# A change to a kernel

A Trainium2 kernel in Tile. Each change is traced through the code before it is run; then its result is given, and at the end why.

## The inputs

From the reference program:

~~~python
kernel_name = 'mk_seq_postln_d1_jaxref_r2_72dee5'
_drawn_inputs = setup_inputs
def setup_inputs(seed: int=0):
    np.random.seed(seed)
    _w = jnp.asarray
    def _L0_attn_setup():
        import jax, jax.numpy as jnp
        import numpy as np
        D_MODEL = 512
        NUM_HEADS = 16
        B, S = (1, 2048)
        key = jax.random.key(seed)
        kx, kq, kk, kv, ko = jax.random.split(key, 5)
        std = (1.0 / D_MODEL) ** 0.5
        def trunc(k):
            return std * jax.random.truncated_normal(k, -3.0, 3.0, (D_MODEL, D_MODEL), dtype=jnp.float32)
        return {'x': jax.random.normal(kx, (B, S, D_MODEL), dtype=jnp.float32), 'W_Q': trunc(kq), 'W_K': trunc(kk), 'W_V': trunc(kv), 'W_O': trunc(ko)}
    _L0_attn_in = _L0_attn_setup()
    def _L0_ffn_setup():
        import jax, jax.numpy as jnp
        import numpy as np
        B, S, D, E = (2, 1024, 512, 8)
        key = jax.random.key(seed)
        ks = jax.random.split(key, 5)
        x = jax.random.normal(ks[0], (B, S, D), dtype=jnp.float32)
        router_w = jax.random.normal(ks[1], (E, D), dtype=jnp.float32) * 0.02
        router_b = jnp.zeros((E,), dtype=jnp.float32)
        expert_w = jax.random.normal(ks[2], (E, D, D), dtype=jnp.float32) * 0.02
        expert_b = jnp.zeros((E, D), dtype=jnp.float32)
        return {'x': x, 'router_w': router_w, 'router_b': router_b, 'expert_w': expert_w, 'expert_b': expert_b}
    _L0_ffn_in = _L0_ffn_setup()
    _d = {'L0_attn_x': _L0_attn_in['x'], 'L0_attn_W_Q': _L0_attn_in['W_Q'], 'L0_attn_W_K': _L0_attn_in['W_K'], 'L0_attn_W_V': _L0_attn_in['W_V'], 'L0_attn_W_O': _L0_attn_in['W_O'], 'L0_ffn_router_w': _L0_ffn_in['router_w'], 'L0_ffn_router_b': _L0_ffn_in['router_b'], 'L0_ffn_expert_w': _L0_ffn_in['expert_w'], 'L0_ffn_expert_b': _L0_ffn_in['expert_b']}
    _x0 = _d['L0_attn_x']
    _d['L0_attn_x'] = jax.random.normal(jax.random.fold_in(jax.random.key(seed), 1), (8, 1024, 512), dtype=_x0.dtype)
    del _x0
    return _d
def setup_inputs(seed=0):
    import zlib
    import numpy as np
    out = dict(_drawn_inputs(seed))
    spreads = {'L0_ffn_router_b': (0.0, 0.1), 'L0_ffn_expert_b': (0.0, 0.347)}
    factors = {}
    for name, (base, spread) in spreads.items():
        noise = np.random.default_rng([zlib.crc32(name.encode()), seed]).standard_normal(out[name].shape)
        drawn = base * np.exp(spread * noise) if base else spread * noise
        out[name] = jnp.asarray(drawn.astype(out[name].dtype))
    for name, factor in factors.items():
        out[name] = (out[name] * factor).astype(out[name].dtype)
    return out
~~~

## The kernel

This version passes the check below. Parts that the changes do not touch are left out, as marked.

~~~python
import math
from contextlib import ExitStack
import concourse.bass as bass
import concourse.tile as tile
from concourse import mybir
from concourse._compat import with_exitstack
from concourse.masks import make_identity
F32 = mybir.dt.float32
BF16 = mybir.dt.bfloat16
I32 = mybir.dt.int32
AF = mybir.ActivationFunctionType
ALU = mybir.AluOpType
AX = mybir.AxisListType
PSUM = bass.MemoryType.PSUM
DRAM = bass.MemoryType.DRAM
P = 128
HD = 32
# ... lines 18 to 24 stand in the diff
    B, S, D = x.shape
    E = rwT.shape[1]
    NH = D // HD
    NK = D // P
    HG = P // HD
    NQT = S // P
    TT = B * NQT
    T0 = TT - LATE * NQT
    EARLY = -(-(T0 * P - E * (P - 1)) // P)
    LEFT = T0 - EARLY
    T1 = LATE * NQT + LEFT
    TOKS = (T0, T1)
    NTILE = (EARLY, (T1 * P + E * (P - 1)) // P)
    SLOTS = (T0, NTILE[1])
    NTOK = B * S
    scale = 1.0 / math.sqrt(HD)
    const = ctx.enter_context(tc.tile_pool(name="const", bufs=1))
    dram = ctx.enter_context(tc.tile_pool(name="dram", bufs=1, space=DRAM))
# ... lines 43 to 45 left out
    def bank(name):
        return ps_1.tile([P, 512], F32, tag="bank", name=name)
    ident = const.tile([P, P], F32, name="ident")
    make_identity(nc, ident)
    ident_b = const.tile([P, P], BF16, name="ident_b")
    make_identity(nc, ident_b)
    before = const.tile([P, P], F32, name="before")
    nc.gpsimd.memset(before, 1.0)
    nc.gpsimd.affine_select(
        out=before, in_=before, compare_op=ALU.is_gt, fill=0.0, base=0,
        pattern=[[1, P]], channel_multiplier=-1,
    )
    ones = const.tile([P, P], F32, name="ones")
    nc.gpsimd.memset(ones, 1.0)
    eps = const.tile([P, 1], F32, name="eps")
    nc.gpsimd.memset(eps, EPS)
    rev_i = const.tile([P, E], I32, name="rev_i")
    nc.gpsimd.iota(rev_i, pattern=[[-1, E]], base=E, channel_multiplier=0)
    rev = const.tile([P, E], F32, name="rev")
    nc.vector.tensor_copy(rev, rev_i)
    first_i = const.tile([P, max(NTILE)], I32, name="first_i")
# ... lines 67 to 81 stand in the diff
    nc.scalar.dma_start(out=rb_sb, in_=rb.to_broadcast([P, E]))
# ... lines 83 to 93 stand in the diff
    def tile3(name, shape, dt=F32):
        return route_p.tile(shape, dt, tag=name, name=name)
    def route(s):
        v = {}
        nt, own = TOKS[s], (T0, LATE * NQT)[s]
# ... lines 99 to 106 stand in the diff
            v["pr"] = pr = at("r_a")[:, :own]
            nc.vector.tensor_tensor(pr, lg, top.unsqueeze(2).to_broadcast(sho), ALU.subtract)
            nc.scalar.activation(pr, pr, AF.Exp)
        def records_of_tokens():
            top, pr = v["top"], v["pr"]
            den = tile3("r_den", [P, T0])[:, :own]
# ... lines 113 to 134 stand in the diff
            n = nt * E
            ps = bank(f"{name}_ps_{s}")
            nc.tensor.matmul(
                ps[:, :n], lhsT=which, rhs=v["hot"].rearrange("p t e -> p (t e)"), start=True, stop=True
            )
            v[name] = at(f"r_{name}")
            nc.vector.tensor_copy(v[name].rearrange("p t e -> p (t e)"), ps[:, :n])
        def running_sum(step, src, dst):
            src, dst = v[src], at(dst)
            nc.vector.tensor_copy(dst[:, :step, :], src[:, :step, :])
            nc.vector.tensor_tensor(dst[:, step:, :], src[:, step:, :], src[:, : nt - step, :], ALU.add)
            v["src"] = dst
        steps, src = [], "each"
        for i in range(math.ceil(math.log2(nt))):
            steps.append(lambda step=2**i, src=src, dst=("r_a", "r_b")[i % 2]: running_sum(step, src, dst))
            src = "src"
        def less(name, a):
            b = tile3(name, [P, E])
# ... lines 153 to 155 left out
        def sum_up(a):
            for e in range(1, E):
                nc.vector.tensor_tensor(a[:, e : e + 1], a[:, e : e + 1], a[:, e - 1 : e], ALU.add)
        def ends():
            cnt_i = tile3("r_cnt_i", [P, E], I32)
            nc.vector.tensor_scalar_add(cnt_i, v["src"][:, nt - 1, :], float(P - 1 if s else 0))
            nc.vector.tensor_scalar(
                cnt_i, cnt_i, 7, 7, ALU.logical_shift_right, ALU.logical_shift_left
            )
            v["end"] = end = tile3(f"r_end{s}", [P, E])
            nc.vector.tensor_copy(end, cnt_i)
            sum_up(end)
            if not s:
                nc.vector.tensor_scalar_min(end, end, float(EARLY * P))
            v["base"] = less("r_base", end)
        def left_over():
            v["full"] = full = tile3("r_full", [P, E])
            nc.vector.tensor_tensor(full, v["end"], v["base"], ALU.subtract)
            past = tile3("r_past", [P, E])
            nc.vector.tensor_tensor(past, v["src"][:, nt - 1, :], full, ALU.subtract)
            sum_up(past)
            v["skip"] = skip = less("r_skip", past)
            nc.vector.tensor_tensor(skip, skip, v["end"], ALU.subtract)
            nc.vector.tensor_scalar_add(skip, skip, float(EARLY * P))
        def place():
            pos = v["src"]
            nc.vector.tensor_tensor(pos, pos, v["each"], ALU.subtract)
            nc.vector.tensor_tensor(pos, pos, v["rank"], ALU.add)
        def place_left_over():
            pos, over = v["src"], v["each"]
            nc.vector.tensor_tensor(over, pos, v["full"].unsqueeze(1).to_broadcast(sh), ALU.is_ge)
            nc.vector.tensor_tensor(over, over, v["skip"].unsqueeze(1).to_broadcast(sh), ALU.mult)
            nc.vector.tensor_tensor(pos, pos, over, ALU.add)
        def slot_of_each():
            pos = v["src"]
            nc.vector.tensor_tensor(pos, pos, v["base"].unsqueeze(1).to_broadcast(sh), ALU.add)
# ... lines 192 to 211 stand in the diff
            )
            ex = tile3("r_ex", [P, max(NTILE)])[:, : NTILE[s]]
# ... lines 214 to 239 stand in the diff
        def __init__(self, raw):
            self.raw = raw
            self.got, self.turned, self.y, self.normed = {}, {}, {}, {}
            self.todo = [(s, j) for s in range(2) for j in range(NTILE[s])]
        def prepare(self, st):
            pool = lambda name, bufs: st.enter_context(tc.tile_pool(name=name, bufs=bufs))
            self.fp, bp = pool("ffn", 4), pool("bias", 1)
            eb_sb = bp.tile([E, D], F32, name="eb_sb")
            nc.sync.dma_start(out=eb_sb, in_=eb.rearrange("a (e o) -> (a e) o", e=E))
            eb_parts = bp.tile([E, 3, D], BF16, name="eb_parts")
            self.bias = bp.tile([3, E, D], BF16, name="bias")
            self.ones = bp.tile([3, P], BF16, name="bias_ones")
            nc.vector.memset(self.ones, 1.0)
            for i in range(3):
                nc.vector.tensor_copy(eb_parts[:, i], eb_sb)
                if i < 2:
                    nc.vector.tensor_tensor(eb_sb, eb_sb, eb_parts[:, i], ALU.subtract)
# ... lines 257 to 268 left out
        def fetch(self, i):
# ... lines 270 to 272 left out
            if i % 2 == 0:
                self.pair = self.raw.tile([P, 2, D], F32, tag="raw", name=f"g_{s}_{j}")
            g = self.pair[:, i % 2]
            nc.gpsimd.indirect_dma_start(
                out=g,
                out_offset=None,
                in_=x1[: NTOK if s else T0 * P, :],
                in_offset=bass.IndirectOffsetOnAxis(ap=gat[s][:, j : j + 1], axis=0),
                bounds_check=(NTOK if s else T0 * P) - 1,
                oob_is_err=True,
            )
            e = nc.values_load(
# ... lines 285 to 288 left out
                skip_runtime_bounds_check_because="a count of at most E, cut to E - 1",
            )
            self.got[s, j] = g, e
        def turn(self, s, j):
            g, _ = self.got[s, j]
            t_ps = bank(f"gT_ps_{s}_{j}")
            for k in range(NK):
                nc.tensor.transpose(t_ps[:, k * P : (k + 1) * P], g[:, k * P : (k + 1) * P], ident)
            gT = self.fp.tile([P, NK, P], F32, tag="gT", name=f"gT_{s}_{j}")
            nc.scalar.copy(gT.rearrange("p k t -> p (k t)"), t_ps)
            self.turned[s, j] = gT
        def times(self, s, j):
            _, e = self.got[s, j]
            gT = self.turned.pop((s, j))
            self.y[s, j] = y_ps = ps_s.tile([P, 2, 512], F32, tag="s", name=f"y_{s}_{j}")[:, 0]
            nc.tensor.matmul(
                y_ps, lhsT=self.ones, rhs=self.bias[:, bass.ds(e, 1), :].rearrange("p a o -> p (a o)"),
                start=True, stop=False,
            )
            for k in range(NK):
                nc.tensor.matmul(
                    y_ps, lhsT=gT[:, k, :],
                    rhs=big[:, bass.ds(e, 1), k, :].rearrange("p a o -> p (a o)"),
                    start=False, stop=(k == NK - 1),
# ... lines 313 to 319 stand in the diff
            nc.vector.bn_aggr(mv, stats)
            rstd = self.fp.tile([P, 1], F32, tag="rstd", name=f"yrstd_{s}_{j}")
            nc.scalar.activation(rstd, mv[:, 1:2], AF.Sqrt, bias=eps)
            self.normed[s, j] = h, mv, rstd
        def store(self, s, j):
            h, mv, rstd = self.normed.pop((s, j))
            nc.vector.reciprocal(rstd, rstd)
            nc.vector.tensor_scalar(h, h, mv[:, 0:1], rstd, ALU.subtract, ALU.mult)
            nc.gpsimd.indirect_dma_start(
                out=out,
                out_offset=bass.IndirectOffsetOnAxis(ap=sca[s][:, j : j + 1], axis=0),
                in_=h,
                in_offset=None,
                bounds_check=NTOK - 1,
                oob_is_err=False,
            )
    def attention():
        with ExitStack() as st:
# ... lines 338 to 344 left out
            NG = NH // HG
            NC = S // 512
            NP = B * NG
            HALF = NQT // 2
# ... lines 349 to 354 left out
            ones_b = const.tile([P, P], BF16, name="ones_b")
            nc.gpsimd.memset(ones_b, 1.0)
            wide_mask = const.tile([P, 640], BF16, name="wide_mask")
            nc.gpsimd.memset(wide_mask, 0.0)
            nc.gpsimd.affine_select(
                out=wide_mask[:, 512:], in_=wide_mask[:, 512:], compare_op=ALU.is_ge, fill=-MASKED,
                base=0, pattern=[[-1, P]], channel_multiplier=1,
            )
            parts = const.tile([P, NQT, HG, HD], BF16, name="parts")
            nc.gpsimd.memset(parts, 0.0)
            rwx = const.tile([P, NK, HD], F32, name="rwx")
            nc.gpsimd.memset(rwx, 0.0)
            rwc = const.tile([P, NK, HD], F32, name="rwc")
            nc.gpsimd.memset(rwc, 0.0)
            power = const.tile([P, HALF], F32, name="power")
            nc.gpsimd.memset(power, -0.5)
            fold = const.tile([P, E], F32, name="fold")
            nc.vector.tensor_tensor(fold, ident[:, 0:E], ident[:, HD : HD + E], ALU.add)
            for k in range(2, NK):
                nc.vector.tensor_tensor(fold, fold, ident[:, k * HD : k * HD + E], ALU.add)
# ... lines 375 to 379 left out
            def load_x(b, c, k0=0, k1=NK):
                xT_sb[b, c] = big[:, 3 + c]
                nc.sync.dma_start(
                    out=xT_sb[b, c][:, k0:k1],
                    in_=xT[b].rearrange("(k p) s -> p k s", p=P)[:, k0:k1, c * 512 : c * 512 + 512],
                )
            def halves(name, mm, after, get=bank):
                cell = {}
                def first():
                    cell["ps"] = get(name)
                    for k in range(NK // 2):
                        mm(cell["ps"], k)
                def second():
                    for k in range(NK // 2, NK):
                        mm(cell["ps"], k)
                    after(cell["ps"])
                return first, second
            def project_qk(n, c, name, get=bank):
                b, g = divmod(n, NG)
                dst = Q if name == "wq" else K
                if c == 0:
                    at = 2 * (name == "wk")
                    dst[n] = big[:, 5 + n % 3, at : at + 2, :].rearrange("p k t -> p (k t)")
                cols = slice(c * 512, c * 512 + 512)
                def mm(ps, k):
                    nc.tensor.matmul(
                        ps, lhsT=w_sb[name][:, k, g * P : (g + 1) * P], rhs=xT_sb[b, c][:, k, :],
                        start=(k == 0), stop=(k == NK - 1),
                    )
                def after(ps):
                    if name == "wq":
                        nc.vector.tensor_scalar_mul(dst[n][:, cols], ps, -scale)
                    else:
                        nc.vector.tensor_copy(dst[n][:, cols], ps)
                return halves(f"ps_{name}_{n}_{c}", mm, after, get)
            v_free = list(range(NQT + HALF))
            v_slot = {}
            def project_v(b, i):
                c, o = divmod(i * P, 512)
                def after(ps):
                    v_slot[b, i] = v_free.pop(0)
                    V[b, i] = vp.tile([P, D], F32, tag=f"V{v_slot[b, i]}", name=f"V_{b}_{i}")
                    nc.vector.tensor_copy(V[b, i], ps)
                return halves(
                    f"psv_{b}_{i}",
                    lambda ps, k: nc.tensor.matmul(
                        ps, lhsT=xT_sb[b, c][:, k, o : o + P], rhs=w_sb["wv"][:, k, :],
# ... lines 427 to 430 left out
            def part(qt, c0, c1, at=0, to=0):
                return qt, c0, c1, at, to + c0
            m_units = [[part(2, 0, 384), part(0, 0, 128, 384, 384)], [part(4, 0, 512)]]
            m_units += [[part(4, 512, 640), part(1, 0, 256, 128, 640)]]
            m_units += [[part(5, 0, 384)], [part(5, 384, 768)], [part(6, 0, 448)], [part(6, 448, 896)]]
            m_units += [[part(3, 0, 512)], [part(7, 0, 512)], [part(7, 512, 1024)]]
            assert S == 1024 and sum(c1 - c0 for us in m_units for _, c0, c1, _, _ in us) == P * 36
            NU = len(m_units)
            low, lowA, sums, raws = {}, {}, {}, {}
            rows_todo, rows_at, logged, split = [], {}, {}, {}
            def maxima(n, u):
                if u == 0:
                    low[n] = small.tile([P, NQT, HG], F32, tag="low", name=f"low_{n}")
                    lowA[n] = small.tile([P, NQT, HG], F32, tag="lowA", name=f"lowA_{n}")
                    sums[n] = small.tile([P, NQT, HG], F32, tag="sums", name=f"sums_{n}")
                tiles = [ps_s.tile([P, 2, 512], F32, tag="s", name=f"m_{n}_{u}_{pr}") for pr in range(2)]
                for qt, c0, c1, at, _ in m_units[u]:
                    for h in range(HG):
                        r = slice(h * HD, h * HD + HD)
                        nc.tensor.matmul(
                            tiles[h // 2][:, h % 2, at : at + c1 - c0], lhsT=Q[n][r, qt * P : (qt + 1) * P],
                            rhs=K[n][r, c0:c1], start=True, stop=True,
                        )
                for h in range(HG):
                    if m_units[u][0][1] == 0:
                        raws[n, h] = raw.tile([P, S], F32, tag="raw", name=f"raw_{n}_{u}_{h}")
                    for qt, c0, c1, at, to in m_units[u]:
                        w, last = c1 - c0, c1 == (qt + 1) * P
                        least = low[n] if last else lowA[n]
                        nc.vector.tensor_tensor_reduce(
                            out=raws[n, h][:, to : to + w], in0=tiles[h // 2][:, h % 2, at : at + w],
                            in1=wide_mask[:, 640 - w :] if last else wide_mask[:, :w],
                            scale=1.0, scalar=lowA[n][:, qt, h : h + 1] if c0 else -MASKED,
                            op0=ALU.add, op1=ALU.min, accum_out=least[:, qt, h : h + 1],
                        )
                        if last:
                            rows_todo.append((n, qt, h, raws[n, h], to - c0))
            credit = [0.0]
            def exp_sums(t):
                room = NRAW - (HG if m_units[(t + 1) % NU][0][1] == 0 else 0)
                credit[0] = min(credit[0], 0) + P * 36 * HG / NU
                while rows_todo:
# ... lines 473 to 475 left out
                    n, qt, h, a, to = rows_todo.pop(0)
# ... lines 477 to 482 left out
                    if (qt, h) == (NQT - 1, HG - 1):
                        nc.scalar.activation(sums[n], sums[n], AF.Ln)
                        logged[n] = t
            def split_maxima(n):
                t = sums[n]
                nc.vector.tensor_tensor(t, t, low[n], ALU.subtract)
                nc.vector.tensor_copy(parts[:, :, :, 0], t)
                for i in range(1, 3):
                    nc.vector.tensor_tensor(t, t, parts[:, :, :, i - 1], ALU.subtract)
                    nc.vector.tensor_copy(parts[:, :, :, i], t)
            def turn_maxima(n):
                assert split[n]
                t_ps = ps_1.tile([P, S], BF16, tag="bank", name=f"mT_ps_{n}")
                for qt in range(NQT):
                    nc.tensor.transpose(
                        t_ps[:, qt * P : (qt + 1) * P], parts[:, qt].rearrange("p h d -> p (h d)"), ident_b
                    )
                mT[n] = small.tile([P, S], BF16, tag="mT", bufs=2, name=f"mT_{n}")
                nc.vector.tensor_copy(mT[n], t_ps)
            s_units = [(0, (0,)), (0, (1,)), (0, (2, 3))]
            s_units += [(1, js) for js in ((0,), (6, 7), (1,), (5,), (2,), (3,), (4,))]
            assert len(s_units) == NU
            p_sb, acc = {}, {}
            def blocks(u):
                c, js = s_units[u]
                at = 0
                for j in js:
                    q0 = max(c * 512, j * P)
                    yield j, q0, c * 512 + 512 - q0, at
                    at += c * 512 + 512 - q0
            def exps(n, u):
                c, js = s_units[u]
                tiles = [ps_s.tile([P, 2, 512], F32, tag="s", name=f"s_{n}_{u}_{pr}") for pr in range(2)]
                for j, q0, w, at in blocks(u):
                    for h in range(HG):
                        r = slice(h * HD, h * HD + 3)
                        nc.tensor.matmul(
                            tiles[h // 2][:, h % 2, at : at + w], lhsT=ones_b[r, :], rhs=mT[n][r, q0 : q0 + w],
                            start=True, stop=False,
                        )
                    for h in range(HG):
                        r = slice(h * HD, h * HD + HD)
                        nc.tensor.matmul(
                            tiles[h // 2][:, h % 2, at : at + w], lhsT=K[n][r, j * P : (j + 1) * P],
                            rhs=Q[n][r, q0 : q0 + w], start=False, stop=True,
                        )
                wide = at + w
                for pr in range(2):
                    p = prob.tile([P, 2, 512], F32, tag="p", name=f"p_{n}_{u}_{pr}")
                    nc.scalar.activation(p[:, :, :wide], tiles[pr][:, :, :wide], AF.Exp, scale=-1.0)
                    for j, q0, w, at in blocks(u):
                        if j * P >= c * 512:
                            nc.gpsimd.affine_select(
                                out=p[:, :, at : at + P], in_=p[:, :, at : at + P], compare_op=ALU.is_ge,
                                fill=0.0, base=0, pattern=[[0, 2], [1, P]], channel_multiplier=-1,
                            )
                    p_sb[n, u, pr] = p
            def values(n, u):
                b, g = divmod(n, NG)
                c, js = s_units[u]
                first, last = u in (0, 3), u in (2, NU - 1)
                if first:
                    acc[n] = ps_v.tile([P, 512], F32, tag="pv", name=f"pv_{n}_{c}")
                ps = [p_sb.pop((n, u, pr)) for pr in range(2)]
                for j, q0, w, at in blocks(u):
                    for h in range(HG):
                        ch = (g * HG + h) * HD
                        nc.tensor.matmul(
                            acc[n][h * HD : h * HD + HD, 512 - w :], lhsT=V[b, j][:, ch : ch + HD],
                            rhs=ps[h // 2][:, h % 2, at : at + w], start=first, stop=last and j == js[-1],
                        )
                    if g == NG - 1 and c == NC - 1:
                        v_free.append(v_slot.pop((b, j)))
                if last:
                    if c == 0:
                        ctxT[n] = cp.tile([P, S], F32, tag="ctx", name=f"ctx_{n}")
                    nc.vector.tensor_copy(ctxT[n][:, c * 512 : c * 512 + 512], acc.pop(n))
            def fetch_h(b, qt):
                if (b, qt) not in H and qt < NQT:
                    H[b, qt] = hp.tile([P, D], F32, tag="h", name=f"h_{b}_{qt}")
                    nc.sync.dma_start(out=H[b, qt], in_=x[b, qt * P : (qt + 1) * P, :])
            rstd = {}
            later = []
            def output(b, qt, get=bank):
                def after(o_ps):
                    h = H[b, qt]
                    nc.vector.tensor_tensor(h, o_ps, h, ALU.add)
                    if qt == 0:
                        MV[b] = small.tile([P, NQT, 2], F32, tag="mv", name=f"mv_{b}")
                        rstd[b] = small.tile([P, NQT], F32, tag="rstd", name=f"rstd_{b}")
                    stats = small.tile([P, 6], F32, tag="stats", name=f"stats_{b}_{qt}")
                    nc.vector.bn_stats(stats, h)
                    nc.vector.bn_aggr(MV[b][:, qt, :], stats)
                    q0 = qt - HALF + 1
                    if q0 % HALF == 0:
                        r = rstd[b][:, q0 : qt + 1]
# ... lines 579 to 584 stand in the diff
                        ps, lhsT=ctxT[b * NG + k][:, qt * P : (qt + 1) * P], rhs=w_sb["wo"][:, k, :],
                        start=(k == 0), stop=(k == NK - 1),
                    ),
                    after, get,
                )
                def fetch_and_first():
                    fetch_h(b, qt)
                    fetch_h(b, qt + 1)
                    first()
                return fetch_and_first, second
            def normalize(b, qt):
                h, t = H.pop((b, qt)), b * NQT + qt
                nc.vector.tensor_scalar(
# ... lines 598 to 605 stand in the diff
                    nc.tensor.matmul(ps[:, :E], lhsT=ones, rhs=rw_sb[:, k, :], start=(k == 0), stop=(k == NK - 1))
                mean = small.tile([P, E], F32, tag="rw_mean", bufs=1, name="rw_mean_sb")
                nc.vector.tensor_scalar_mul(mean, ps[:, :E], 1.0 / D)
                for k in range(NK):
                    nc.vector.tensor_tensor(rwx[:, k, :E], rw_sb[:, k, :], mean, ALU.subtract)
            def router_of_ctx(k):
                cell = {}
                def turn():
                    t_ps = bank(f"woT_ps_{k}")
# ... lines 615 to 620 left out
                def times():
                    ps = bank(f"rwc_ps_{k}")
                    for o in range(NK):
                        nc.tensor.matmul(
                            ps[:, :E], lhsT=cell["t"][:, o * P : (o + 1) * P], rhs=rwx[:, o, :E],
                            start=(o == 0), stop=(o == NK - 1),
                        )
                    nc.vector.tensor_copy(rwc[:, k, :E], ps[:, :E])
                return [turn, times]
            L = {}
            def logits_x(b, c, get=bank):
                ps = get(f"lx_{b}_{c}")
                for k in range(NK):
                    nc.tensor.matmul(
                        ps[k * HD : (k + 1) * HD, :], lhsT=rwx[:, k, :], rhs=xT_sb[b, c][:, k, :],
                        start=True, stop=True,
                    )
                L[b, c] = work.tile([P, 512], F32, tag=f"l{c}", name=f"l_{b}_{c}")
                nc.vector.tensor_copy(L[b, c], ps)
            def logits_ctx(b, c, get=bank):
                ps = get(f"lc_{b}_{c}")
                for k in range(NK):
                    nc.tensor.matmul(
                        ps[k * HD : (k + 1) * HD, :], lhsT=rwc[:, k, :],
                        rhs=ctxT[b * NG + k][:, c * 512 : c * 512 + 512], start=True, stop=True,
                    )
                nc.vector.tensor_tensor(L[b, c], ps, L[b, c], ALU.add)
            def turn_logits(b, get=bank):
                ps = get(f"lt_{b}")
                for qt in range(NQT):
                    c, o = divmod(qt * P, 512)
                    nc.tensor.matmul(
                        ps[:, qt * E : (qt + 1) * E], lhsT=L[b, c][:, o : o + P], rhs=fold, start=True, stop=True
                    )
                nc.vector.tensor_copy(
                    logits[:, b * NQT : (b + 1) * NQT, :].rearrange("p t e -> p (t e)"), ps[:, : NQT * E]
                )
            def finish_logits(b):
                a, sh = logits[:, b * NQT : (b + 1) * NQT, :], [P, NQT, E]
                nc.vector.tensor_tensor(a, a, rstd[b].unsqueeze(2).to_broadcast(sh), ALU.mult)
                nc.vector.tensor_tensor(a, a, rb_sb.unsqueeze(1).to_broadcast(sh), ALU.add)
# ... lines 662 to 668 stand in the diff
                free_at[NP - 3 + i, NU - 1] = [5 + (NP - 3 + i) % 3]
            def maxima_at(t):
                if t < NP * NU:
                    maxima(*divmod(t, NU))
            def after_maxima(t):
                for n in [n for n in logged if logged[n] < t]:
                    del logged[n]
                    split_maxima(n)
                    split[n] = True
# ... lines 678 to 683 stand in the diff
                load_x(0, 0, k, k + 1)
                load_w("wq", wqT, k, k + 1)
            load_w("wk", wkT)
            load_x(0, 1)
            load_w("wv", wvT)
            load_w("wo", woT)
            for c in range(NC):
                for name in ("wq", "wk"):
                    run_all(project_qk(0, c, name, pair_bank))
            fill = [project_qk(1, c, name) for c in range(NC) for name in ("wq", "wk")]
            fill += [project_v(0, i) for i in range(NQT)]
            for t in range(LEAD):
                maxima_at(t)
                if fill:
                    run_all(fill.pop(0))
                exp_sums(t)
                after_maxima(t)
                if t == LEAD - 1:
                    center_router()
            turn_maxima(0)
            moe = experts(raw)
            for n in range(NP):
                b, g = divmod(n, NG)
                fill = []
                if n + 2 < NP:
                    fill += [project_qk(n + 2, c, name) for c in range(NC) for name in ("wq", "wk")]
                if g < 2:
                    if b:
                        fill += [output(b - 1, qt) for qt in range(g * HALF, (g + 1) * HALF)]
                    else:
                        fill += [router_of_ctx(k) for k in range(g * 2, g * 2 + 2)]
# ... lines 715 to 751 stand in the diff
                        moe.fetch(u - NU + AHEAD)
                    if (n, u) in free_at:
                        for i in free_at[n, u]:
                            load_expert(i)
                assert not fill or n == NP - 1
            values(NP - 1, NU - 1)
            st2.close()
            moe.prepare(st)
            for c in range(NC):
                logits_ctx(B - 1, c, pair_bank)
            moe.turn(*moe.todo[0])
            run_all(output(B - 1, HALF, pair_bank))
            assert not ewT_todo
            for i in range(len(moe.todo) + 1):
                qt = HALF + 1 + i
                if qt < NQT:
                    run_all(output(B - 1, qt, pair_bank))
                if qt == NQT:
                    turn_logits(B - 1, pair_bank)
                assert i + AHEAD != EARLY or not pieces
                moe.step(i)
                for _ in range(2 if i % 3 else 1):
                    if later or pieces:
                        (later or pieces).pop(0)()
    with tc.manual_schedule():
        attention()
def kernel(L0_attn_x, L0_attn_W_Q, L0_attn_W_K, L0_attn_W_V, L0_attn_W_O,
           L0_ffn_router_w, L0_ffn_router_b, L0_ffn_expert_w, L0_ffn_expert_b):
    import numpy as np
    import concourse.bacc as bacc
# ... lines 782 to 798 left out
    for name, a in arrays.items():
        a = np.ascontiguousarray(a)
        ins[f"in_{name}"] = a
        args.append(nc.dram_tensor(f"in_{name}", a.shape, mybir.dt.from_np(a.dtype), kind="ExternalInput").ap())
    b, s, d = x.shape
    args.append(nc.dram_tensor("out_0", (b * s, d), F32, kind="ExternalOutput").ap())
# ... lines 805 to 808 left out
~~~

## The check

Each version is built for the chip and then run in the instruction-level simulator with its race detector on. The run must end, and the outputs must be finite and agree with the reference within bounds. A version can fail by a data race, a semaphore race, a deadlock, NaN or inf, wrong values, a read of memory that it has not written, or a refusal by the build. The simulator fills memory that was never written with NaN and refuses most reads of bytes that still belong to an earlier tile. Tile gives a tile its slot at its first write; tiles of one tag take their slots in the order in which the code first writes them, while other ready work may be reordered; a deadlock over slots is found when the kernel is built.

## Change 1, to the kernel above

~~~diff
--- before.py
+++ after.py
@@ -18,7 +18,6 @@
 LATE = 2
 EPS = 1e-5
 MASKED = -1e30
-ROW = 128
 @with_exitstack
 def attn_moe_kernel(ctx: ExitStack, tc: tile.TileContext, x, xT, wqT, wkT, wvT, woT, rwT, rb, ewT, eb, out):
     nc = tc.nc
@@ -67,15 +66,13 @@
     nc.gpsimd.iota(first_i, pattern=[[P, max(NTILE)]], base=0, channel_multiplier=0)
     first = const.tile([P, max(NTILE)], F32, name="first")
     nc.vector.tensor_copy(first, first_i)
-    tok_i = const.tile([P, TT], I32, name="tok_i")
-    nc.gpsimd.iota(tok_i, pattern=[[P, TT]], base=0, channel_multiplier=1)
-    tok = const.tile([P, TT], F32, name="tok")
-    nc.vector.tensor_copy(tok, tok_i)
-    empty_i = const.tile([P, SLOTS[1]], I32, name="empty_i")
-    nc.gpsimd.iota(empty_i, pattern=[[1, SLOTS[1]]], base=NTOK, channel_multiplier=SLOTS[1])
-    empty = const.tile([P, SLOTS[1], 3], F32, name="empty")
-    nc.gpsimd.memset(empty, 0.0)
-    nc.vector.tensor_copy(empty[:, :, 0], empty_i)
+    count_i = const.tile([P, P], I32, name="count_i")
+    nc.gpsimd.iota(count_i, pattern=[[1, P]], base=0, channel_multiplier=0)
+    count_b = const.tile([P, P], BF16, name="count_b")
+    nc.vector.tensor_copy(count_b, count_i)
+    nc.gpsimd.iota(count_i[:, 0:1], pattern=[[0, 1]], base=0, channel_multiplier=1)
+    own_p = const.tile([P, 1], F32, name="own_p")
+    nc.vector.tensor_copy(own_p, count_i[:, 0:1])
     rw_sb = const.tile([P, NK, E], F32, name="rw_sb")
     nc.scalar.dma_start(out=rw_sb, in_=rwT.rearrange("(k p) e -> p k e", p=P))
     rb_sb = const.tile([P, E], F32, name="rb_sb")
@@ -83,11 +80,10 @@
     logits = const.tile([P, TT, E], F32, name="logits")
     big = const.tile([P, E, NK, D], F32, name="big")
     x1 = dram.tile([NTOK, D], F32, name="x1")
-    slots = [dram.tile([SLOTS[s] * P, ROW], F32, name=f"slots_{s}", tag=f"slots_{s}") for s in range(2)]
-    records = [t.rearrange("(j p) c -> p j c", p=P)[:, :, 0:3] for t in slots]
-    nc.scalar.dma_start(out=records[1], in_=empty)
     route_p = ctx.enter_context(tc.tile_pool(name="route", bufs=1))
+    FIELDS = 6
     rec = [None] * 2
+    weight = [None] * 2
     gat = [None] * 2
     sca = [None] * 2
     exp_of = [None] * 2
@@ -99,8 +95,8 @@
         sh, sho, sht = [P, nt, E], [P, own, E], [P, NTILE[s], E]
         lg = logits[:, s * T0 : s * T0 + own, :]
         at = lambda name: tile3(name, [P, T0, E])[:, :nt, :]
-        token = tile3(f"r_token{s}", [P, 3 * nt + ROW - 3])
-        token3 = token[:, : 3 * nt].rearrange("p (t c) -> p t c", c=3)
+        values = tile3(f"r_values{s}", [P, nt, FIELDS], BF16)
+        GROUP = 4
         def weights():
             v["top"] = top = tile3("r_top", [P, T0])[:, :own]
             nc.vector.tensor_reduce(top, lg, AX.X, ALU.max)
@@ -113,22 +109,29 @@
             nc.vector.tensor_reduce(den, pr, AX.X, ALU.add)
             nc.vector.reciprocal(den, den)
             nc.vector.tensor_tensor(pr, pr, den.unsqueeze(2).to_broadcast(sho), ALU.mult)
-            nc.vector.memset(token[:, 3 * nt :], 0.0)
-            nc.vector.tensor_copy(token3[:, :own, 0], tok[:, s * T0 : s * T0 + own])
             nc.vector.tensor_reduce(top, pr, AX.X, ALU.max)
-            nc.vector.tensor_copy(token3[:, :own, 1], top)
+            nc.vector.tensor_scalar_add(values[:, :own, 0], count_b[:, s * T0 : s * T0 + own], 1.0)
+            nc.vector.tensor_copy(values[:, :own, 1], own_p.to_broadcast([P, own]))
+            part = tile3("r_part", [P, T0])[:, :own]
+            nc.vector.tensor_copy(part, top)
+            for i in range(3):
+                nc.vector.tensor_copy(values[:, :own, 3 + i], part)
+                if i < 2:
+                    nc.vector.tensor_tensor(part, part, values[:, :own, 3 + i], ALU.subtract)
             if s:
-                nc.sync.dma_start(out=token3[:, own:, :], in_=records[0][:, EARLY:, :])
+                nc.vector.tensor_copy(
+                    values[:, own:, :], rec[0][:, :, EARLY:].rearrange("p f t -> p t f")
+                )
         def expert_of_token():
             top, pr = v["top"], v["pr"]
             oh = at("r_b")[:, :own]
             nc.vector.tensor_tensor(oh, pr, top.unsqueeze(2).to_broadcast(sho), ALU.is_equal)
             nc.vector.tensor_tensor(oh, oh, rev.unsqueeze(1).to_broadcast(sho), ALU.mult)
-            nc.vector.tensor_reduce(token3[:, :own, 2], oh, AX.X, ALU.max)
+            nc.vector.tensor_reduce(values[:, :own, 2], oh, AX.X, ALU.max)
         def one_hot():
             v["hot"] = hot = at("r_hot")
             nc.vector.tensor_tensor(
-                hot, rev.unsqueeze(1).to_broadcast(sh), token3[:, :, 2].unsqueeze(2).to_broadcast(sh),
+                hot, rev.unsqueeze(1).to_broadcast(sh), values[:, :, 2].unsqueeze(2).to_broadcast(sh),
                 ALU.is_equal,
             )
         def count(name, which):
@@ -192,20 +195,54 @@
             nc.vector.tensor_tensor(pos, pos, v["hot"], ALU.mult)
             slot = tile3("r_slot", [P, T0])[:, :nt]
             nc.vector.tensor_reduce(slot, pos, AX.X, ALU.add)
-            v["slot_i"] = slot_i = tile3(f"r_slot_i{s}", [P, nt], I32)
-            nc.vector.tensor_copy(slot_i, slot)
-        def scatter(t0, t1):
-            for t in range(t0, min(t1, nt)):
-                nc.gpsimd.indirect_dma_start(
-                    out=slots[s][:, :],
-                    out_offset=bass.IndirectOffsetOnAxis(ap=v["slot_i"][:, t : t + 1], axis=0),
-                    in_=token[:, 3 * t : 3 * t + ROW],
-                    in_offset=None,
-                    bounds_check=P * SLOTS[s] - 1,
-                    oob_is_err=True,
-                )
+            both = tile3("r_both", [P, 2, T0], I32)[:, :, :nt]
+            nc.vector.tensor_copy(both[:, 1], slot)
+            nc.vector.tensor_scalar(both[:, 0], both[:, 1], 7, None, ALU.logical_shift_right)
+            nc.vector.tensor_scalar(both[:, 1], both[:, 1], P - 1, None, ALU.bitwise_and)
+            v["at"] = at_b = tile3("r_at", [P, 2, T0], BF16)[:, :, :nt]
+            nc.vector.tensor_copy(at_b, both)
+        def places(t0):
+            n = min(GROUP, nt - t0)
+            shp, sht = [P, n, P], [P, n, SLOTS[s]]
+            name = ("r_a", "r_b")[t0 // GROUP % 2]
+            v["in_tile"] = in_tile = tile3(name, [P, GROUP, P], BF16)[:, :n]
+            nc.vector.tensor_tensor(
+                in_tile, count_b.unsqueeze(1).to_broadcast(shp),
+                v["at"][:, 1, t0 : t0 + n].unsqueeze(2).to_broadcast(shp), ALU.is_equal,
+            )
+            v["tile"] = tile = tile3("r_hot", [P, GROUP, max(SLOTS)], BF16)[:, :n, : SLOTS[s]]
+            nc.vector.tensor_tensor(
+                tile, count_b[:, : SLOTS[s]].unsqueeze(1).to_broadcast(sht),
+                v["at"][:, 0, t0 : t0 + n].unsqueeze(2).to_broadcast(sht), ALU.is_equal,
+            )
+        def filled(t0):
+            n = min(GROUP, nt - t0)
+            sh = [P, FIELDS, SLOTS[s]]
+            v["fill"] = fill = []
+            for i in range(n):
+                if i % 2 == 0:
+                    pair = tile3(("r_rank", "r_each")[i // 2], [P, 2, FIELDS, max(SLOTS)], BF16)
+                fill.append(pair[:, i % 2, :, : SLOTS[s]])
+                nc.vector.tensor_tensor(
+                    fill[i], v["tile"][:, i].unsqueeze(1).to_broadcast(sh),
+                    values[:, t0 + i].unsqueeze(2).to_broadcast(sh), ALU.mult,
+                )
+        def to_slots(t0):
+            if t0 < 0:
+                return
+            n, in_tile = min(GROUP, nt - t0), v["in_tile"]
+            ps = bank(f"rec_ps_{s}_{t0}")[:, : FIELDS * SLOTS[s]].rearrange("p (f j) -> p f j", f=FIELDS)
+            for i in range(n):
+                nc.tensor.matmul(
+                    ps, lhsT=in_tile[:, i], rhs=v["fill"][i], start=(i == 0), stop=(i == n - 1)
+                )
+            if t0 == 0:
+                rec[s] = tile3(f"r_rec{s}", [P, FIELDS, SLOTS[s]])
+                nc.vector.tensor_copy(rec[s], ps)
+            else:
+                nc.vector.tensor_tensor(rec[s], rec[s], ps, ALU.add)
         def experts_of_tiles():
-            past = tile3("r_tiles", [P, max(NTILE), E])[:, : NTILE[s]]
+            past = tile3("r_b", [P, max(NTILE), E])[:, : NTILE[s]]
             nc.vector.tensor_tensor(
                 past, first[:, : NTILE[s]].unsqueeze(2).to_broadcast(sht),
                 v["end"].unsqueeze(1).to_broadcast(sht), ALU.is_ge,
@@ -214,26 +251,41 @@
             nc.vector.tensor_reduce(ex, past, AX.X, ALU.add)
             exp_of[s] = tile3(f"r_ex_i{s}", [P, NTILE[s]], I32)
             nc.vector.tensor_scalar_min(exp_of[s], ex, float(E - 1))
-        def fetch_records():
-            rec[s] = tile3(f"r_rec{s}", [P, NTILE[s], 3])
-            nc.sync.dma_start(out=rec[s], in_=records[s][:, : NTILE[s], :])
         def rows():
-            sca[s] = tile3(f"r_sca{s}", [P, NTILE[s]], I32)
-            nc.vector.tensor_copy(sca[s], rec[s][:, :, 0])
-            gat[s] = tile3(f"r_gat{s}", [P, NTILE[s]], I32)
-            nc.vector.tensor_scalar_min(gat[s], rec[s][:, :, 0], float(NTOK - 1))
+            n = NTILE[s]
+            r = rec[s][:, :, :n]
+            weight[s] = tile3(f"r_weight{s}", [P, n])
+            nc.vector.tensor_tensor(weight[s], r[:, 3], r[:, 4], ALU.add)
+            nc.vector.tensor_tensor(weight[s], weight[s], r[:, 5], ALU.add)
+            row, none = tile3("r_row", [P, max(NTILE)])[:, :n], tile3("r_none", [P, max(NTILE)])[:, :n]
+            nc.vector.tensor_scalar(row, r[:, 0], -1.0, float(P), ALU.add, ALU.mult)
+            nc.vector.tensor_tensor(row, row, r[:, 1], ALU.add)
+            nc.vector.tensor_scalar(none, r[:, 0], 0.0, float(NTOK + P), ALU.is_equal, ALU.mult)
+            nc.vector.tensor_tensor(row, row, none, ALU.add)
+            sca[s] = tile3(f"r_sca{s}", [P, n], I32)
+            nc.vector.tensor_copy(sca[s], row)
+            gat[s] = tile3(f"r_gat{s}", [P, n], I32)
+            nc.vector.tensor_scalar_min(gat[s], row, float(NTOK - 1))
         def wait():
             pass
+        def on_bank(f):
+            f.bank = True
+            return f
         return (
-            [weights, wait, records_of_tokens, expert_of_token, wait, one_hot, wait]
-            + [lambda: count("rank", before), lambda: count("each", ones)]
+            [weights, wait, records_of_tokens, expert_of_token, one_hot]
+            + [on_bank(lambda: count("rank", before)), on_bank(lambda: count("each", ones))]
             + steps + [ends]
             + ([] if s else [left_over])
             + [place]
             + ([] if s else [place_left_over])
             + [slot_of_each, experts_of_tiles]
-            + [lambda t=t: scatter(t, t + 2) for t in range(0, nt, 2)]
-            + [wait, fetch_records, wait, rows]
+            + [
+                f
+                for t0 in range(0, nt, GROUP)
+                for f in (on_bank(lambda t=t0: (to_slots(t - GROUP), places(t))), lambda t=t0: filled(t))
+            ]
+            + [on_bank(lambda: to_slots((nt - 1) // GROUP * GROUP))]
+            + [rows]
         )
     AHEAD = 5
     class experts:
@@ -313,7 +365,7 @@
                 )
         def norm(self, s, j):
             (h, _), y_ps = self.got.pop((s, j)), self.y.pop((s, j))
-            nc.vector.scalar_tensor_tensor(h, y_ps, rec[s][:, j, 1:2], h, ALU.mult, ALU.add)
+            nc.vector.scalar_tensor_tensor(h, y_ps, weight[s][:, j : j + 1], h, ALU.mult, ALU.add)
             stats = self.fp.tile([P, 6], F32, tag="stats", name=f"ystats_{s}_{j}")
             nc.vector.bn_stats(stats, h)
             mv = self.fp.tile([P, 2], F32, tag="mv", name=f"ymv_{s}_{j}")
@@ -579,6 +631,8 @@
                         nc.vector.tensor_scalar_add(r, MV[b][:, q0 : qt + 1, 1], EPS)
                         nc.gpsimd.tensor_tensor(r, r, power[:, :HALF], ALU.pow)
                         later.extend(lambda q=q: normalize(b, q) for q in range(q0, qt + 1))
+                        if qt == NQT - 1:
+                            later.insert(1, lambda: finish_logits(b))
                 first, second = halves(
                     f"o_{b}_{qt}",
                     lambda ps, k: nc.tensor.matmul(
@@ -598,8 +652,6 @@
                     h, h, MV[b][:, qt, 0:1], rstd[b][:, qt : qt + 1], ALU.subtract, ALU.mult
                 )
                 nc.sync.dma_start(out=x1[t * P : (t + 1) * P, :], in_=h)
-                if qt == NQT - 1:
-                    later.append(lambda: finish_logits(b))
             def center_router():
                 ps = bank("rw_mean")
                 for k in range(NK):
@@ -662,7 +714,7 @@
                 if b in (B - LATE - 1, B - 1):
                     pieces.extend(route(b // (B - 1)))
             LEAD = NU + 3
-            FREE = (2, NU - 1)
+            FREE = (1, 2, 4, 5)
             pieces = []
             free_at = {(NP - 4, 0): [2], (NP - 3, 8): [0, 1, 3, 4]}
             for i in range(3):
@@ -678,6 +730,12 @@
             def run_all(fs):
                 for f in fs:
                     f()
+            is_open = [False]
+            def half():
+                if fill:
+                    f = fill.pop(0)
+                    run_all(f)
+                    is_open[0] ^= bool(f)
             def pair_bank(name):
                 return ps_s.tile([P, 2, 512], F32, tag="s", name=name)[:, 0]
             for k in range(NK):
@@ -715,37 +773,39 @@
                 elif b + 1 < B:
                     fill += [project_v(b + 1, i) for i in range((g - 2) * HALF, (g - 1) * HALF)]
                 if n == NP - 1:
-                    fill = [()] * HALF + [output(b, qt) for qt in range(HALF)]
-                side, end = {}, {}
+                    fill = [((), ())] * HALF + [output(b, qt) for qt in range(HALF)]
+                fill = [[f] if f else [] for fs in fill for f in fs]
+                free = FREE if len(fill) == 2 * NU - len(FREE) else range(1, 2 * NU + 1 - len(fill))
+                if len(fill) <= NU or n == NP - 1:
+                    free = ()
+                end = {}
                 if g == 0 and b:
-                    side[2] = lambda: logits_ctx(b - 1, 0)
-                    end[5] = lambda: logits_ctx(b - 1, 1)
+                    end[2] = lambda: logits_ctx(b - 1, 0)
+                    end[6] = lambda: logits_ctx(b - 1, 1)
                     end[8] = lambda: turn_logits(b - 1)
                 if g == 1:
-                    side[2] = lambda: logits_x(b, 0)
-                    end[5] = lambda: logits_x(b, 1)
+                    end[2] = lambda: logits_x(b, 0)
+                    end[6] = lambda: logits_x(b, 1)
                 if n + 1 < NP:
-                    side[NU - 1] = lambda: turn_maxima(n + 1)
+                    end[NU - 1] = lambda: turn_maxima(n + 1)
                 for u in range(NU):
                     t = n * NU + u + LEAD
                     maxima_at(t)
-                    f = fill.pop(0) if fill and u not in FREE else ()
-                    run_all(f[:1])
-                    if u in side:
-                        side[u]()
+                    half()
                     exps(n, u)
                     exp_sums(t)
-                    run_all(f[1:])
+                    if u not in free:
+                        half()
                     if n or u:
                         values(*divmod(n * NU + u - 1, NU))
+                    after_maxima(t)
                     if u in end:
                         end[u]()
-                    after_maxima(t)
-                    if g == 1 and b + 1 < B and u in (2, 5):
-                        load_x(b + 1, (2, 5).index(u))
+                    if g == 1 and b + 1 < B and u in (2, 6):
+                        load_x(b + 1, (2, 6).index(u))
                     if later:
                         later.pop(0)()
-                    if pieces:
+                    if pieces and not (is_open[0] and hasattr(pieces[0], "bank")):
                         pieces.pop(0)()
                     if n == NP - 1 and u > NU - 1 - AHEAD:
                         assert not pieces and not rows_todo
~~~

### Trace

1. Hunks in order.
 - `ROW` is dropped.
 - `tok`, `empty` and the DRAM slot tables go. `count_b` [128,128] BF16 and `own_p` [128,1] come.
 - `weight` is added.
 - `token` becomes `values` BF16 [128,nt,6], with the weight split in three.
 - The scatter becomes `places`, `filled` and `to_slots`, on tags r_a, r_b, r_hot, r_rank, r_each and one "bank" tile per group. `rec` is now [128,6,SLOTS] in SBUF.
 - `past` moves to tag r_b.
 - `rows` decodes the token number, and bank pieces are marked.
 - `norm` reads `weight`.
 - `finish_logits` moves from the end of `normalize` to `later.insert(1, ...)`.
 - `FREE` changes, `half()` runs single halves, `side` merges into `end`, and `load_x` moves to u = 2 and 6.

2. Constants: TT=64, T0=48, EARLY=ceil(5128/128)=41, LEFT=7, T1=23, NTILE=(41,30), SLOTS=(48,30), NTOK=8192, NU=10, NP=32, HALF=4.

3. Is BF16 exact for the fields? Token tile plus one is at most 64, partition at most 127, reversed expert at most 8. Slot/128 is at most 47 and slot&127 at most 127. All are integers below 256, so exact. The weight is three BF16 parts with residuals taken in F32. One-hot matmuls place each record with F32 accumulation. An empty slot gives (0-1)*128+0+8320 = 8192: `sca` drops it (`oob_is_err=False`) and `gat` clamps it to 8191. This closes.

4. Do the reused tags lose live data? For nt=48 six running sums end in r_b; `slot_of_each` is its last reader, and `past` on r_b follows. For nt=23 five sums end in r_a, and `past` takes r_b harmlessly. `places(0)` takes r_a and r_hot after `slot_of_each`. `filled(4)` rewrites r_rank and r_each after `to_slots(0)` has issued its matmuls. `to_slots(t-4)` runs before `places(t)` replaces `v["in_tile"]`. The last calls are 44 for s=0 and 20 with n=3 for s=1, which reads only written fills. Output widths are 288 and 180 F32 columns, inside one bank. `rec[0][:, :, 41:]` is [128,6,7], matching `values[:, 16:, :]`. This closes.

5. Can a "bank" request fall between two halves of a projection? The pool's `bufs` is in lines left out, so take one buffer as the hard case. With 16 halves and free=(1,2,4,5), the counts after u=0..9 are 2,3,4,6,7,8,10,12,14,16. Calls in `end` at 2, 6, 8 and 9 see 4, 10, 14 and 16, all even. With 12 halves free is 1..8, giving 2,3,4,5,6,7,8,9,10,12; the same units see 4, 8, 10 and 12. Route pieces marked `bank` are held while `is_open[0]` is true. No bank request lands on an open tile.

6. Are Q, K and x ready and free at the new times? All eight halves of `project_qk(n+2)` are done by u=5 (16 case) or u=6 (12 case). `maxima` of n+2 starts at u=7, because LEAD is 13. At g=1, c=0 is projected by u=2 and c=1 by u=6, and `load_x(b+1, ...)` follows each. `logits_x` runs in `end` just before each load. At g=3 the first `project_v` finish is the tenth half, at u=6, when values of units 3 and 4 have already freed V slots 0, 6 and 7. These close.

7. Does the first route finish in time? `finish_logits(5)` is inserted at n=25, u=9 and runs at n=26, u=0. It adds 5+2+6+1+1+1+1+2+24+1+1 = 45 pieces. From there to n=31, u=5 are 56 units, and bank holds cost at most two per n over four n. The assert holds.

8. Does every `finish_logits(b)` still follow `turn_logits(b)`? For b below 7, `turn_logits(b)` runs at g=0, u=8 of the next batch, while `output(b, 7)` ends at g=1, u=9. The order holds. The last batch uses the tail loop and needs its own trip.

9. Tail entry. At n=31 the fill is eight empties then eight halves, with free=(). `output(7,3)` ends at u=7 and adds normalize 0..3; units 7, 8 and 9 pop three, leaving one. Before the loop `output(7,4)` runs.
 - i=0: qt=5; `2 if i % 3 else 1` gives one pop, `normalize(7,3)`.
 - i=1: qt=6; `later` and `pieces` are empty.
 - i=2: qt=7. `after` extends `later` with normalize 4..7, then inserts at 1: [n4, finish, n5, n6, n7]. Two pops follow: `normalize(7,4)` and `finish_logits(7)`.
 - i=3: qt=8=NQT, and only here does `turn_logits(B - 1, pair_bank)` run.

10. Could anything write those logits earlier? `turn_logits(b)` writes `logits[:, b*NQT:(b+1)*NQT, :]`, here columns 56..63, and the `end[8]` call uses `b - 1`, at most 6. The printed writers are that copy and `finish_logits`. At i=2 `nc.vector.tensor_tensor(a, a, rstd[b]...)` therefore reads `logits[:, 56:64, :]`, const bytes nobody has written: NaN in the simulator. Before the change `finish_logits` was appended by `normalize(7,7)`, popped at i=4, after i=3.

11. What follows? At i=3 `turn_logits` overwrites the NaN with raw logits that never receive rstd or `rb_sb`. Route 1 begins after n5..n7, on those raw numbers, so its experts and softmax weights would be wrong as well. The unwritten read comes first.

12. Forecast: the slot arithmetic, tag reuse and bank parity hold. The early insertion makes the last batch read its logits one trip before they are produced, on every schedule, since the code's own order fixes it. The expected first failure is that never-written read, with intermediate NaN and then wrong values as its consequences.

Verdict before the run: it reads memory that it has not written, or goes out of bounds (chance of passing: 4 in 100).

### Result

The version read memory that it had not written, or went out of bounds.

~~~text
RuntimeError: Attempt to read data for sbuf tensor logits_105 (id: 20) accessed memory that's uninitialized
~~~

## Trying a fix

Step 9 found it: `logits_105` is the const tile `logits`, whose columns 56 to 63 `finish_logits(7)` reads at i=2, while `turn_logits(B - 1, pair_bank)` first writes them at i=3. The repair moves that write directly behind the two `logits_ctx` calls that feed it.

~~~diff
--- before.py
+++ after.py
@@ -820,4 +820,5 @@
             for c in range(NC):
                 logits_ctx(B - 1, c, pair_bank)
+            turn_logits(B - 1, pair_bank)
             moe.turn(*moe.todo[0])
             run_all(output(B - 1, HALF, pair_bank))
@@ -827,6 +828,4 @@
                 if qt < NQT:
                     run_all(output(B - 1, qt, pair_bank))
-                if qt == NQT:
-                    turn_logits(B - 1, pair_bank)
                 assert i + AHEAD != EARLY or not pieces
                 moe.step(i)
~~~

Both halves of `L` are complete before the moved call, and `rstd[7]` is complete before `finish_logits(7)` at i=2, so its operands are written. Before the loop no expert product holds a `ps_s` slot, and the tile closes at once with its copy. Route 1 has 30 pieces, done well before the assert at i=36. What remains is a fault that the NaN hid, in the second route's values or in its tag reuse. Chance of passing: 87 in 100.

The patched version passed the check.

The run confirms that the NaN read is gone and that nothing behind it fails; the patched version was not run on a chip. The patch cures the fault by issuing the producer before the loop, and every part of the change stays. The new position was tested only together with the removal of the old call.

## Why change 1 failed

The rule that decides the case comes from the stated check: memory that was never written may as a rule not be read. Before the change the append in `normalize` kept it. `normalize(7, 7)` was popped at i = 4 and `finish_logits(7)` right after it, past i = 3.

By the code's order a chip would be harmed too (not run). Finish would scale stale bytes, `turn_logits` would then overwrite them with logits lacking `rstd` and `rb_sb`, and route 1 would use those.

The trace in hindsight. The forecast was right. Step 9 decided it by running the tail queue by hand, and step 10 tied it to the old place at i = 4. The recount agrees on 45 pieces against 56 units with at most 8 holds, on half counts 4, 10, 14, 16 and 4, 8, 10, 12, and on 288 and 180 columns. Step 5 took one buffer as the hard case, because the bank pool's `bufs` is in left-out lines. Step 6 is loose in one detail: 0, 6 and 7 are the block numbers `j` whose slots are freed, and they are also the slot numbers only for the first batch, because `v_free` hands the slots out in another order later. Its conclusion does not depend on that. The patched version, which keeps the rest, settles the doubts of steps 3 to 7 for the simulator only.

To carry over. When a change moves a deferred call forward in a work queue, replay the queue through the epilogue as well as the steady loop. There the producer of its input may be issued by a separate condition that did not move.
